# A change to a kernel

A Trainium2 kernel in Tile for eight cores. Each change is traced through the code before it is run; then its result is given, and at the end why.

## The inputs

From the reference program:

~~~python
kernel_name = 'mk_decoder_postln_d1_seqx_r4_97d4a1'
~~~

The reference program's inputs, by name, type and shape, before any split over the cores:

~~~text
x: bfloat16 [32, 128, 1024]
ctx_4096: bfloat16 [32, 128, 1024]
L0_attn_wq: bfloat16 [1024, 1024]
L0_attn_wk: bfloat16 [256, 1024]
L0_attn_wv: bfloat16 [256, 1024]
L0_attn_wo: bfloat16 [1024, 1024]
L0_xattn_weight: bfloat16 [128, 128, 3]
L0_ffn_A: bfloat16 [8, 16, 1024]
L0_ffn_B: bfloat16 [8, 1024, 16]
L0_ffn_Wr: bfloat16 [8, 1024]
L0_ffn_br: bfloat16 [8]
~~~

## The kernel

This version passes the check below.

~~~python
import math
import ml_dtypes
import numpy as np
from concourse import bass, mybir
from concourse.libnrt import PhysicalAddress, logical_to_physical_core_id
from concourse.kernels.custom_comms.operand import get_peer_info
B8 = ("core_a", "core_b", "hbm")
BF = mybir.dt.bfloat16
F32 = mybir.dt.float32
I32 = mybir.dt.int32
ACT = mybir.ActivationFunctionType
ALU = mybir.AluOpType
AX = mybir.AxisListType
ENG = mybir.EngineType
NB = 4
D = 1024
LN_EPS = 1e-5
COS_EPS = 1e-8
SCALE = 1.0 / math.sqrt(32.0)
HUGE = 3e38
SAFE = 1e18
G_BUFS = 9
HALVES = ((0, 0, 512), (1, 0, 512))
QUARTERS = ((0, 0, 256), (0, 256, 256), (1, 0, 256), (1, 256, 256))
def input_shard_spec():
    return {"x": (B8, None, None), "ctx_4096": (B8, None, None)}
def phys_of(logical):
    return PhysicalAddress.from_phys(logical_to_physical_core_id(logical))
def host_tables():
    ident = np.eye(128, dtype=np.float32)
    rot = np.zeros((128, 128), np.float32)
    for h in range(4):
        for d in range(16):
            rot[h * 32 + d, h * 32 + d + 16] = -1.0
            rot[h * 32 + d + 16, h * 32 + d] = 1.0
    up = np.arange(128)[None, :] >= np.arange(128)[:, None]
    mask_qk = np.where(up.T, HUGE, -HUGE).astype(np.float32)
    onehot = np.zeros((128, 64), np.float32)
    onehot[:, 31] = 1.0
    ones = np.ones((128, 128), np.float32)
    bf = np.concatenate([ident, rot.T, rot, mask_qk, ones, onehot], axis=1)
    inv = 1.0 / 10000.0 ** (np.arange(0, 32, 2, dtype=np.float32) / 32)
    fr = np.arange(128, dtype=np.float32)[:, None] * inv[None, :]
    emb = np.concatenate([fr, fr], axis=-1).T
    cs = np.concatenate([np.tile(np.cos(emb), (4, 1)), np.tile(np.sin(emb), (4, 1))], axis=1)
    return np.ascontiguousarray(bf.astype(ml_dtypes.bfloat16)), np.ascontiguousarray(cs.astype(np.float32))
def kernel(tc, ins, outs):
    nc = tc.nc
    x, ctx = ins["x"], ins["ctx_4096"]
    wq, wk, wv, wo = (ins["L0_attn_w" + s] for s in "qkvo")
    xw = ins["L0_xattn_weight"]
    fA, fB, fW, fb = (ins["L0_ffn_" + s] for s in ("A", "B", "Wr", "br"))
    out = outs[0]
    nc.scalar.preload_act_table_set("natural_log_exp_and_others")
    bf_np, cs_np = host_tables()
    bf_dram = nc.inline_tensor(bf_np, name="tab_bf")
    cs_dram = nc.inline_tensor(cs_np, name="tab_cs")
    with (
        tc.sbuf_pool(name="keep", bufs=1) as keep,
        tc.sbuf_pool(name="work", bufs=1) as work,
        tc.sbuf_pool(name="tiny", bufs=6) as tiny,
        tc.tile_pool(name="dram", bufs=1, space=bass.MemoryType.DRAM) as dram,
        tc.psum_pool(name="ps", bufs=1) as ps,
    ):
        replay = []
        def small(name):
            return ps.tile([128, 512], F32, tag="ol" if replay else "y", bufs=2 if replay else 4, name=name)
        def smallb(name):
            return ps.tile([128, 8, 128], BF, tag="y", bufs=4, name=name)
        def side(name, dtype=F32):
            return ps.tile([128, 512] if dtype == F32 else [128, 8, 128], dtype, tag="ol", bufs=2, name=name)
        def bank(name):
            return ps.tile([128, 512], F32, tag="sc", bufs=2, name=name)
        gath = [None, None, keep.tile([128, 7, D], BF, name="gath2")[:]]
        tails = [keep.tile([128, 7, D // 2], BF, name=f"tail{h}")[:] for h in range(2)]
        wr16 = dram.tile([16, D], BF, name="wr16")
        rnd = dram.tile([NB * D + 1], F32, name="rnd")
        simd = dram.tile([2, NB * D + 4], BF, name="simd")
        x_sb = keep.tile([128, NB, D], BF, name="x_sb")
        early = [keep.tile([128, 8 * D], BF, tag=f"early{k}", name=f"early{k}") for k in range(2)]
        wqT = early[0][:].rearrange("p (i c g m) -> p i c g m", i=8, c=2, g=4)
        xT = early[1][:, 0:4096].rearrange("p (i t) -> p i t", i=8)
        wkT = early[1][:, 4096:6144].rearrange("p (i t) -> p i t", i=8)
        wvT = early[1][:, 6144:8192].rearrange("p (i t) -> p i t", i=8)
        woT = keep.tile([128, 2, 4, D], BF, name="woT")
        kT = keep.tile([128, 2, 2, 512], BF, name="kT")
        V = keep.tile([128, NB, 256], BF, name="V")
        t1 = keep.tile([128, 2, 4, 512], BF, name="t1")
        t2 = keep.tile([128, 2, 4, 512], BF, name="t2")
        attnT = keep.tile([128, 2, 4, 512], BF, name="attnT")
        S = keep.tile([128, 3, NB, D], BF, name="S")
        AT = keep.tile([128, 8, 144], BF, name="AT")
        Bt = keep.tile([128, 128, 8], BF, name="Bt")
        Wc = keep.tile([128, 3, 128], BF, name="Wc")
        brow = keep.tile([1, 8], BF, name="brow")
        tb = keep.tile([128, 704], BF, name="tb")
        cs = keep.tile([128, 256], F32, name="cs")
        minus_half = keep.tile([128, 1], F32, name="minus_half")
        acc = keep.tile([128, NB, 12], F32, name="acc")
        flag = keep.tile([1, 1], I32, name="flag")
        x1 = [keep.tile([128, D], BF, name=f"x1_{b}") for b in range(NB)]
        x2 = [keep.tile([128, D], BF, name=f"x2_{b}") for b in range(NB)]
        ot = x1
        loT = [keep.tile([128, 128], BF, name=f"loT_{b}") for b in range(NB)]
        ident, rotT, rot, mask_qk, ones = (tb[:, i * 128:(i + 1) * 128] for i in range(5))
        onehot = tb[:, 640:704]
        cosb = cs[:, 0:128].unsqueeze(1).to_broadcast([128, 4, 128])
        sinb = cs[:, 128:256].unsqueeze(1).to_broadcast([128, 4, 128])
        def v4(ap):
            return ap.rearrange("p (b s) -> p b s", b=4)
        def bsl(b):
            return slice(b * 128, (b + 1) * 128)
        junk = keep.tile([128, 512], BF, name="junk")
        nc.vector.memset(junk[:], 0.0)
        nc.vector.memset(minus_half[:], -0.5)
        ln_eps = keep.tile([128, 1], F32, name="ln_eps")
        nc.vector.memset(ln_eps[:], LN_EPS)
        nc.sync.dma_start(out=tb[:, 0:128], in_=bf_dram[:, 0:128])
        for b in range(NB):
            nc.sync.dma_start(out=x_sb[:, b, :], in_=x[b, :, :])
        p = ps.tile([128, 512], F32, tag="ol", bufs=2, name="warm")
        for _ in range(9):
            nc.tensor.matmul(p[:], junk[:, 0:128], junk[:], start=True, stop=True)
        for c in range(2):
            nc.sync.dma_start_transpose(wkT[:, :, bsl(c)], wk[bsl(c), :])
        wq_parts = []
        def load_wq(c):
            for r in range(4):
                t = work.tile([128, D], BF, tag="g", bufs=G_BUFS, name="wqn")
                nc.sync.dma_start_transpose(t[:].rearrange("p (i o) -> p i o", i=8), wq[bsl(c * 4 + r), :])
                wq_parts.append(t)
        nc.sync.dma_start(out=cs[:], in_=cs_dram[:, :])
        nc.sync.dma_start(out=tb[:, 128:704], in_=bf_dram[:, 128:704])
        load_wq(0)
        for c in range(2):
            nc.sync.dma_start_transpose(wvT[:, :, bsl(c)], wv[bsl(c), :])
        e = [S[:, 0, b, :] for b in range(NB)]
        for b in range(NB):
            nc.sync.dma_start(out=e[b], in_=ctx[b, :, :])
        load_wq(1)
        for t in range(8):
            nc.sync.dma_start_transpose(woT[:, :, :, bsl(t)].rearrange("p c r o -> p (c r) o"), wo[bsl(t), :])
        xwn = work.tile([128, 128, 3], BF, name="xwn")
        nc.sync.dma_start(out=xwn[:], in_=xw[:, :, :])
        nc.sync.dma_start(out=brow[:], in_=fb[:].unsqueeze(0))
        for i in range(2):
            nc.sync.dma_start(out=wr16[i * 8:(i + 1) * 8, :], in_=fW[:, :])
        bn = work.tile([128, 8, 8, 16], BF, name="bn")
        nc.sync.dma_start(out=bn[:].rearrange("p h o r -> p h (o r)"),
                          in_=fB[:, :, :].rearrange("h (p o) r -> p h (o r)", o=8))
        nc.sync.dma_start_transpose(AT[:, :, 0:128], fA[:, :, :].rearrange("h r d -> (h r) d"))
        nc.sync.dma_start_transpose(AT[:, :, 128:144], wr16[:, :])
        for b in range(NB):
            p = smallb("xp")
            for i in range(8):
                nc.tensor.transpose(p[:, i, :], x_sb[:, b, bsl(i)], ident)
            (nc.scalar.copy if b % 2 else nc.vector.tensor_copy)(xT[:, :, bsl(b)], p[:])
        kps = []
        for c in range(2):
            p = small("kp")
            for i in range(8):
                nc.tensor.matmul(p[:], wkT[:, i, bsl(c)], xT[:, i, :], start=(i == 0), stop=(i == 7))
            kc = work.tile([128, 512], BF, tag="kc", bufs=2, name="kc")
            ks = work.tile([128, 512], BF, tag="ks", bufs=2, name="ks")
            nc.vector.tensor_mul(v4(kc[:]), v4(p[:]), cosb)
            nc.vector.tensor_mul(v4(ks[:]), v4(p[:]), sinb)
            kps.append((kc, ks))
        for c in range(2):
            kc, ks = kps[c]
            p1, p2 = small("k1"), small("k2")
            nc.tensor.matmul(p1[:], ident, kc[:], start=True, stop=False)
            nc.tensor.matmul(p1[:], rotT, ks[:], start=False, stop=True)
            nc.scalar.copy(kT[:, 0, c, :], p1[:])
            nc.tensor.matmul(p2[:], rot, kc[:], start=True, stop=False)
            nc.tensor.matmul(p2[:], ident, ks[:], start=False, stop=True)
            nc.scalar.copy(kT[:, 1, c, :], p2[:])
        def v_proj(b):
            p = small("vp")
            for i in range(8):
                nc.tensor.matmul(p[:, 0:256], xT[:, i, bsl(b)], wvT[:, i, :], start=(i == 0), stop=(i == 7))
            nc.scalar.copy(V[:, b, :], p[:, 0:256])
        def keep_warm(n):
            p = ps.tile([128, 512], F32, tag="ol", bufs=2, name="warm")
            for _ in range(n):
                nc.tensor.matmul(p[:], junk[:, 0:128], junk[:], start=True, stop=True)
        def q_proj(c, g):
            p = small("qp")
            for i in range(8):
                nc.tensor.matmul(p[:], wqT[:, i, c, g, :], xT[:, i, :], start=(i == 0), stop=(i == 7))
            nc.vector.tensor_mul(v4(t1[:, c, g, :]), v4(p[:]), cosb)
            nc.vector.tensor_mul(v4(t2[:, c, g, :]), v4(p[:]), sinb)
        def q_perm(c):
            for r in range(4):
                nc.vector.tensor_copy(wqT[:, :, c, :, r * 32:(r + 1) * 32],
                                      wq_parts[c * 4 + r][:].rearrange("p (i g d) -> p i g d", i=8, g=4))
        prods = []
        def products(b):
            e2, ed = S[:, 1, b, :], S[:, 2, b, :]
            prods.append((e2, ed))
            nc.scalar.activation(e2, e[b], ACT.Square)
            nc.vector.memset(ed[:, 0:1], 0.0)
            nc.vector.tensor_mul(ed[:, 1:D], e[b][:, 1:D], e[b][:, 0:D - 1])
        q_perm(0)
        for b in range(NB):
            products(b)
        for g in range(4):
            q_proj(0, g)
        probs = {}
        def att_scores(c, b, h):
            P = work.tile([128, 2, 4, 128], BF, tag="P", bufs=3, name="P")
            for j in range(2):
                r = h * 2 + j
                rs = slice(r * 32, (r + 1) * 32)
                sc = bank("sc")
                for v, t in ((0, t1), (1, t2)):
                    nc.tensor.matmul(v4(sc[:]), kT[rs, v, c, bsl(b)], t[rs, c, :, bsl(b)], start=(v == 0), stop=(v == 1))
                i = c * 4 + r
                nc.scalar.activation(P[:, j].rearrange("p g q -> p (g q)"), sc[:], ACT.Exp, scale=SCALE,
                                     accum_out=acc[:, b, i:i + 1])
                nc.gpsimd.affine_select(out=P[:, j], in_=P[:, j], pattern=[[0, 4], [1, 128]], compare_op=ALU.is_ge,
                                        fill=0.0, base=0, channel_multiplier=-1)
            probs[c, b, h] = P
        def att_values(c, b, h):
            P = probs.pop((c, b, h))
            ol = ps.tile([128, 2, 2, 128], F32, tag="ol", bufs=2, name="ol")
            for u in (1, 0):
                for j in range(2):
                    hv = (c * 4 + h * 2 + j) * 32
                    lhs = ones[:, 0:32] if u else V[:, b, hv:hv + 32]
                    for g in range(4):
                        nc.tensor.matmul(ol[g * 32:(g + 1) * 32, u, j, :], lhs, P[:, j, g, :],
                                         start=True, stop=True)
            lr = work.tile([128, 2, 128], F32, tag="lr", name="lr")
            nc.scalar.activation(lr[:], ol[:, 1], ACT.Ln)
            rr = work.tile([128, 2, 128], F32, tag="rr", bufs=2, name="rr")
            nc.scalar.activation(rr[:], lr[:], ACT.Exp, scale=-1.0, accum_out=acc[:, b, 8 + c * 2 + h:9 + c * 2 + h])
            nc.vector.tensor_mul(attnT[:, c, h * 2:h * 2 + 2, bsl(b)], ol[:, 0], rr[:])
        def attention_true_max(c, b):
            bs, cd = bass.ds(b * 128, 128), bass.ds(c, 1)
            tt = work.tile([128, 2, 4, 128], BF, tag="g", bufs=G_BUFS, name="tt")
            kv = work.tile([128, 3, 128], BF, tag="kc", bufs=2, name="kv")
            for v, t in ((0, t1), (1, t2)):
                nc.vector.tensor_copy(tt[:, v], t[:, cd, :, bs].rearrange("p o g s -> p (o g) s"))
            nc.vector.tensor_copy(kv[:, 0:2, :], kT[:, :, cd, bs].rearrange("p v o s -> p (v o) s"))
            nc.vector.tensor_copy(kv[:, 2, :], V[:].rearrange("p b n -> p (b n)")[:, bass.ds(b * 256 + c * 128, 128)])
            ol = bank("olm")
            for r in range(4):
                rs = slice(r * 32, (r + 1) * 32)
                s = side("sm")
                for g in range(4):
                    for v in range(2):
                        nc.tensor.matmul(s[:, bsl(g)], tt[rs, v, g, :], kv[rs, v, :], start=(v == 0), stop=(v == 1))
                sm = work.tile([128, 4, 128], F32, tag="g", bufs=G_BUFS, name="sm")
                nc.vector.tensor_tensor(sm[:], v4(s[:]), mask_qk.unsqueeze(1).to_broadcast([128, 4, 128]), ALU.min)
                m = tiny.tile([128, 4], F32, tag="m", name="m")
                nc.vector.tensor_reduce(m[:], sm[:], axis=AX.X, op=ALU.max)
                nm = tiny.tile([128, 4], F32, tag="nmx", name="nmx")
                nc.vector.tensor_scalar(nm[:], m[:], -SCALE, None, ALU.mult)
                pm = work.tile([128, 4, 128], BF, tag="P", bufs=3, name="pm")
                z = tiny.tile([128, 4], F32, tag="zx", name="zx")
                for g in range(4):
                    nc.scalar.activation(pm[:, g, :], sm[:, g, :], ACT.Exp, bias=nm[:, g:g + 1], scale=SCALE,
                                         accum_out=z[:, g:g + 1])
                rz = tiny.tile([128, 4], F32, tag="rzx", name="rzx")
                nc.vector.reciprocal(rz[:], z[:])
                nc.vector.tensor_mul(pm[:], pm[:], rz[:].unsqueeze(2).to_broadcast([128, 4, 128]))
                pt = side("pt", BF)
                for g in range(4):
                    nc.tensor.transpose(pt[:, g, :], pm[:, g, :], ident)
                pts = work.tile([128, 512], BF, tag="ks", bufs=2, name="pts")
                nc.vector.tensor_copy(v4(pts[:]), pt[:, 0:4, :])
                for g in range(4):
                    nc.tensor.matmul(ol[g * 32:(g + 1) * 32, bsl(r)], kv[:, 2, rs], pts[:, bsl(g)],
                                     start=True, stop=True)
            nc.vector.tensor_copy(attnT[:, cd, :, bs].rearrange("p o r s -> p (o r) s"), v4(ol[:]))
        live = {}
        def stats(key, h):
            d = live[key]
            if "st" not in d:
                d["st"] = tiny.tile([128, 2, 6], F32, tag="st", name="st")
            nc.vector.bn_stats(d["st"][:, h, :], d["y"][h][:])
        def norm_scale(key, on_act=False):
            d = live[key]
            if "mv" not in d:
                d["mv"] = tiny.tile([128, 2], F32, tag="mv", name="mv")
                d["rs"] = tiny.tile([128, 1], F32, tag="rs", name="rs")
            nc.vector.bn_aggr(d["mv"][:], d["st"][:])
            lv = tiny.tile([128, 1], F32, tag="lv", name="lv")
            d["nb_on"] = nc.vector if on_act else nc.gpsimd
            if on_act:
                nc.scalar.activation(lv[:], d["mv"][:, 1:2], ACT.Ln, bias=ln_eps[:])
                nc.scalar.activation(d["rs"][:], lv[:], ACT.Exp, scale=-0.5)
                return
            nc.vector.tensor_scalar(lv[:], d["mv"][:, 1:2], LN_EPS, None, ALU.add)
            nc.gpsimd.tensor_tensor(d["rs"][:], lv[:], minus_half[:], ALU.pow)
        def norm_apply(key, dst, cuts=HALVES, on_act=False):
            d = live.pop(key)
            mv, rs, y = d["mv"], d["rs"], d["y"]
            nb = tiny.tile([128, 1], F32, tag="nb", name="nb")
            d["nb_on"].tensor_scalar(nb[:], mv[:, 0:1], rs[:], -1.0, ALU.mult, ALU.mult)
            for k, (h, c0, n) in enumerate(cuts):
                src, to = y[h][:, c0:c0 + n], dst[:, h * 512 + c0:h * 512 + c0 + n]
                if k % 2 == 0 and not on_act:
                    nc.vector.tensor_scalar(to, src, mv[:, 0:1], rs[:], ALU.subtract, ALU.mult)
                else:
                    nc.scalar.activation(to, src, ACT.Identity, bias=nb[:], scale=rs[:])
        def stage_a(b, step):
            key = ("A", b)
            if step in "xy":
                h = "xy".index(step)
                d = live.setdefault(key, {"y": []})
                if h == 1:
                    stats(key, 0)
                if len(d["y"]) == h:
                    d["y"].append(small("y1"))
                y = d["y"][h]
                hs = slice(h * 512, (h + 1) * 512)
                nc.tensor.matmul(y[:], ident, x_sb[:, b, hs], start=True, stop=False)
                for i in range(8):
                    nc.tensor.matmul(y[:], attnT[:, i // 4, i % 4, bsl(b)], woT[:, i // 4, i % 4, hs],
                                     start=False, stop=(i == 7))
            elif step == "m":
                stats(key, 1)
                norm_scale(key, on_act=b == NB - 1)
            else:
                norm_apply(key, x1[b])
        def stage_b(b, step):
            key = ("B", b)
            if step == "x":
                if key not in live:
                    y = [small("y2a"), small("y2b")]
                    g = [work.tile([128, D], BF, tag="g", bufs=G_BUFS, name=f"g{k}") for k in range(3)]
                    live[key] = {"y": y, "g": g}
                y, g = live[key]["y"], live[key]["g"]
                nc.vector.tensor_mul(g[1][:], x1[b][:], S[:, 1, b, :])
                for h in range(2):
                    hs = slice(h * 512, (h + 1) * 512)
                    nc.tensor.matmul(y[h][:], ident, x1[b][:, hs], start=True, stop=False)
                for h in range(2):
                    hs = slice(h * 512, (h + 1) * 512)
                    nc.tensor.matmul(y[h][:], Wc[:, 1, :], g[1][:, hs], start=False, stop=False)
                for k in (0, 2):
                    eng = nc.gpsimd if k == 2 and b >= 2 else nc.vector
                    eng.tensor_mul(g[k][:], x1[b][:], S[:, k, b, :])
            elif step == "y":
                y, g = live[key]["y"], live[key]["g"]
                for h in range(2):
                    a0 = 1 if h == 0 else 0
                    a1 = 512 if h == 0 else 511
                    nc.tensor.matmul(y[h][:, a0:512], Wc[:, 0, :], g[0][:, h * 512 + a0 - 1:h * 512 + 511],
                                     start=False, stop=False)
                    nc.tensor.matmul(y[h][:, 0:a1], Wc[:, 2, :], g[2][:, h * 512 + 1:h * 512 + 1 + a1],
                                     start=False, stop=True)
            elif step == "m":
                stats(key, 0)
                stats(key, 1)
                norm_scale(key, on_act=b >= 1)
            else:
                norm_apply(key, x2[b])
        def stage_c(b, step):
            key = ("C", b)
            if step == "x":
                p = side("x2p", BF)
                for i in range(8):
                    nc.tensor.transpose(p[:, i, :], x2[b][:, bsl(i)], ident)
                if key not in live:
                    live[key] = work.tile([128, D], BF, tag="g", bufs=G_BUFS, name="x2T")
                x2T = live[key]
                if b < NB - 1:
                    nc.scalar.copy(x2T[:].rearrange("p (i s) -> p i s", i=8), p[:])
                else:
                    nc.vector.tensor_copy(v4(x2T[:, 0:512]), p[:, 0:4, :])
                    nc.scalar.copy(v4(x2T[:, 512:1024]), p[:, 4:8, :])
            elif step == "y":
                x2T = live[key]
                f = side("f1")
                for i in range(8):
                    nc.tensor.matmul(f[:, 0:136], x2T[:, bsl(i)], AT[:, i, 0:136], start=(i == 0), stop=False)
                nc.tensor.matmul(f[:, 128:136], ones[0:1, :], brow[:], start=False, stop=True)
                nm = tiny.tile([128, 1], F32, tag="nm", name="nm")
                nc.vector.tensor_reduce(nm[:], f[:, 128:136], axis=AX.X, op=ALU.max, negate=True)
                ex = tiny.tile([128, 8], F32, tag="ex", name="ex")
                z = tiny.tile([128, 1], F32, tag="z", name="z")
                nc.scalar.activation(ex[:], f[:, 128:136], ACT.Exp, bias=nm[:], accum_out=z[:])
                live[key] = f, ex, z
            else:
                f, ex, z = live.pop(key)
                rz = tiny.tile([128, 1], F32, tag="rz", name="rz")
                nc.vector.reciprocal(rz[:], z[:])
                lo_ = work.tile([128, 8, 16], BF, tag="lo", bufs=2, name="lo")
                nc.vector.scalar_tensor_tensor(lo_[:], f[:, 0:128].rearrange("p (h r) -> p h r", h=8), rz[:],
                                               ex[:].unsqueeze(2).to_broadcast([128, 8, 16]), ALU.mult, ALU.mult)
                p = side("lop", BF)
                nc.tensor.transpose(p[:, 0, :], lo_[:].rearrange("p h r -> p (h r)"), ident)
                nc.vector.tensor_copy(loT[b][:], p[:, 0, :])
        def stage_e(b, step):
            key = ("E", b)
            if step == "w":
                if key not in live:
                    live[key] = {"y": [small("y3a"), small("y3b")] if b == NB - 1 else [bank("y3a"), bank("y3b")]}
                for h in range(2):
                    hs = slice(h * 512, (h + 1) * 512)
                    nc.tensor.matmul(live[key]["y"][h][:], ident, x2[b][:, hs], start=True, stop=False)
            elif step == "x":
                for h in range(2):
                    hs = slice(h * 512, (h + 1) * 512)
                    nc.tensor.matmul(live[key]["y"][h][:], loT[b][:], Bt[:].rearrange("p a b -> p (a b)")[:, hs],
                                     start=False, stop=True)
            elif step == "m":
                stats(key, 0)
                stats(key, 1)
                norm_scale(key, on_act=True)
            else:
                norm_apply(key, ot[b], cuts=QUARTERS if b == NB - 1 else HALVES, on_act=b < 2)
        def guard():
            lm = tiny.tile([128, 1], F32, tag="lm", name="lm")
            nc.vector.tensor_reduce(lm[:], acc[:], axis=AX.XY, op=ALU.max)
            bad = tiny.tile([128, 1], BF, tag="bad", name="bad")
            nc.vector.tensor_scalar(bad[:], lm[:], SAFE, None, ALU.is_gt)
            pf = ps.tile([128, 512], F32, tag="ol", bufs=2, name="pf")
            nc.tensor.matmul(pf[0:1, 0:1], ones[:, 0:1], bad[:], start=True, stop=True)
            nc.vector.tensor_copy(flag[:], pf[0:1, 0:1])
        sims = {}
        def column_sums():
            pss = sims["pss"] = small("pss")
            for j in range(2):
                for q in range(8):
                    for b in range(NB):
                        nc.tensor.matmul(pss[b * 32:(b + 1) * 32, j * 128:(j + 1) * 128], onehot[:, 31 - q:63 - q],
                                         prods[b][j][:, bsl(q)], start=(q == 0 and j == 0), stop=(q == 7),
                                         skip_group_check=True)
        def similarities():
            pss = sims["pss"]
            ss = work.tile([128, 256], F32, name="ss")
            nc.vector.tensor_copy(ss[:], pss[:, 0:256])
            lg = work.tile([128, 128], F32, name="lg")
            nc.vector.tensor_scalar(lg[:], ss[:, 0:128], COS_EPS * COS_EPS, None, ALU.max)
            nc.scalar.activation(lg[:], lg[:], ACT.Ln)
            rn = work.tile([128, 128], F32, name="rn")
            nc.scalar.activation(rn[:], lg[:], ACT.Exp, scale=-0.5)
            rns = work.tile([128, 128], F32, name="rns")
            nc.gpsimd.memset(rns[:], 0.0)
            zz = work.tile([1, 2], F32, name="zz")
            nc.gpsimd.memset(zz[:], 0.0)
            zb = work.tile([1, 8], BF, name="zb")
            nc.gpsimd.memset(zb[:], 0.0)
            nc.sync.dma_start(out=rnd[0:1].unsqueeze(0), in_=zz[:, 0:1])
            nc.sync.dma_start(out=simd[:, 0:1].rearrange("j o -> o j"), in_=zb[:, 0:2])
            nc.sync.dma_start(out=simd[:, NB * D + 1:NB * D + 4].unsqueeze(0),
                              in_=zb[:, 0:6].rearrange("o (j f) -> o j f", j=2))
            def flat(t, off, b):
                return t[off + b * D:off + (b + 1) * D].rearrange("(q t) -> q t", t=128)
            for b in range(NB):
                nc.sync.dma_start(out=flat(rnd, 1, b), in_=rn[b * 32:b * 32 + 8, :])
            for b in range(NB):
                nc.sync.dma_start(out=rns[b * 32:b * 32 + 8, :], in_=flat(rnd, 0, b))
            sim = work.tile([128, 2, 128], BF, name="sim")
            tmp = work.tile([128, 2, 128], F32, name="tmp")
            nc.gpsimd.tensor_mul(tmp[:, 1, :], ss[:, 0:128], rn[:])
            nc.gpsimd.tensor_mul(sim[:, 1, :], tmp[:, 1, :], rn[:])
            nc.gpsimd.tensor_mul(tmp[:, 0, :], ss[:, 128:256], rn[:])
            nc.gpsimd.tensor_mul(sim[:, 0, :], tmp[:, 0, :], rns[:])
            for b in range(NB):
                nc.sync.dma_start(out=simd[:, 1 + b * D:1 + (b + 1) * D].rearrange("j (q t) -> q j t", t=128),
                                  in_=sim[b * 32:b * 32 + 8])
            for k in (1, 0, 2):
                lo = 0
                for j in range(3):
                    hi = next((c for c in range(128) if (3 * c + k) // 128 > j), 128)
                    off = 2 - k + (1 if j == 2 else 0)
                    src = simd[j % 2, off:off + NB * D]
                    nc.sync.dma_start(out=S[lo:hi, k, :, :].rearrange("p b f -> p (b f)"),
                                      in_=src.partition_broadcast(hi - lo))
                    lo = hi
        def small_weights():
            bn2 = work.tile([128, 8, 8, 16], BF, name="bn2")
            nc.vector.tensor_copy(bn2[:], bn[:].rearrange("p h o r -> p o h r"))
            p = smallb("bp")
            for i in range(8):
                nc.tensor.transpose(p[:, i, :], bn2[:, i].rearrange("p h r -> p (h r)"), ident)
            nc.vector.tensor_scalar(Bt[:].rearrange("p a b -> p b a"), p[:], 16.0, None, ALU.mult)
            p = smallb("xwp")
            for k in range(3):
                nc.tensor.transpose(p[:, k, :], xwn[:, :, k], ident)
            nc.vector.tensor_copy(Wc[:], p[:, 0:3, :])
        done = []
        def run(text):
            for t in text.split():
                done.append(t)
                kind, n = t[0], int(t[1])
                if kind in "SP":
                    (att_scores if kind == "S" else att_values)(n, int(t[2]), "ab".index(t[3]))
                elif kind in "ABCE":
                    {"A": stage_a, "B": stage_b, "C": stage_c, "E": stage_e}[kind](n, t[2])
                elif kind == "Q":
                    q_proj(1, n)
                elif kind == "Y":
                    column_sums()
                elif kind == "G":
                    guard()
                elif kind == "T":
                    similarities()
                elif kind == "W":
                    small_weights()
                elif kind == "V":
                    v_proj(n)
                elif kind == "J":
                    keep_warm(n)
        q_perm(1)
        def finish(b):
            parts = [(b, 0, gath[b])] if b < NB - 1 else [(b, 0, tails[0]), (b + 1, 512, tails[1])]
            for arm in tc.SwitchCoreId(engines=[ENG.Pool, ENG.SP], n=128):
                r = arm.logical % 8
                if r == 0:
                    if b == 0:
                        cc.wait_entry_barrier(synchronizes=gath + tails)
                    ov = out[:, :, :].rearrange("(r b) p f -> b p r f", b=NB)
                    for _, lo, g in parts:
                        hi = lo + D // len(parts)
                        nc.sync.dma_start(out=ov[b, :, 0, lo:hi], in_=ot[b][:, lo:hi])
                    inc = 0
                    for q in range(1, 8):
                        peer = get_peer_info(phys_of(arm.logical + q), arm.pa)
                        inc += peer.peer_dma_mask.bit_count()
                    for k, lo, g in parts:
                        cc.wait_inc(cc.sems[k], inc, acquire=[g])
                        nc.sync.dma_start(out=ov[b, :, 1:8, lo:lo + D // len(parts)], in_=g)
                else:
                    peer = get_peer_info(arm.pa, phys_of(arm.logical - r))
                    for k, lo, g in parts:
                        cc.remote_dma(g[:, r - 1, :], ot[b][:, lo:lo + D // len(parts)], remote_sem=cc.sems[k],
                                      pid=peer.peer_pid, routing_id=peer.peer_routing_id,
                                      dma_engine_mask=peer.peer_dma_mask)
        def check_sums():
            fv = nc.values_load(flag[0:1, 0:1], min_val=0, max_val=128)
            with tc.If(fv > 0):
                with tc.For_i(0, NB, 1, hint_engines=()) as b:
                    with tc.For_i(0, 2, 1, hint_engines=()) as c:
                        attention_true_max(c, b)
                replay.append(True)
                run(" ".join(sorted((t for t in done if t[0] in "ABCE"), key=lambda t: (t[1], t[0]))))
                replay.pop()
        with tc.manual_schedule(engines={ENG.PE}):
            run("V0 S00a Y0 T0 V1 S00b V2 P00a S01a V3 P00b Q0 S01b P01a Q1 Q2 P01b S02a Q3")
            for b in range(2):
                t = keep.tile([128, 8 * D], BF, tag=f"early{b}", name=f"gath{b}")
                gath[b] = t[:, 0:7 * D].rearrange("p (r f) -> p r f", r=7)
            with tc.collective(replica_groups=[list(range(8))], shared_outs=gath + tails, sems=5) as cc:
                run("S02b P02a S10a W0 P02b S10b J2 P10a S11a J2 P10b S11b A0x P11a S12a A0y P11b S12b A0m A1x P12a "
                    "S03a A0n A1y P12b S03b B0x A1m P03a S13a B0y A1n P03b S13b A2x B0m P13a B0n A2y P13b B1x A2m C0x G0 B1y A2n")
                check_sums()
                run("C0y A3x B1m B1n C0z E0w E0x E0m C1x B2x E0n")
                finish(0)
                run("C1y B2y B2m A3y C1z E1w E1x B2n A3m E1m C2x A3n E1n")
                finish(1)
                run("B3x C2y B3y C2z E2w E2x E2m B3m E2n B3n")
                finish(2)
                run("J1 C3x C3y E3w J1 C3z J1 E3x E3m E3n")
                finish(3)
~~~

## The check

Each version is built for the chip and then run in the instruction-level simulator with its race detector on. The run must end, and the outputs must be finite and agree with the reference within bounds. A version can fail by a data race, a semaphore race, a deadlock, NaN or inf, wrong values, a read of memory that it has not written, or a refusal by the build. The simulator fills memory that was never written with NaN and refuses most reads of bytes that still belong to an earlier tile. Tile gives a tile its slot at its first write; tiles of one tag take their slots in the order in which the code first writes them, while other ready work may be reordered; a deadlock over slots is found when the kernel is built.

## Change 1, to the kernel above

~~~diff
--- before.py
+++ after.py
@@ -243,6 +243,7 @@
                 nc.vector.tensor_copy(tt[:, v], t[:, cd, :, bs].rearrange("p o g s -> p (o g) s"))
             nc.vector.tensor_copy(kv[:, 0:2, :], kT[:, :, cd, bs].rearrange("p v o s -> p (v o) s"))
             nc.vector.tensor_copy(kv[:, 2, :], V[:].rearrange("p b n -> p (b n)")[:, bass.ds(b * 256 + c * 128, 128)])
+            sm = work.tile([128, 4, 128], F32, tag="g", bufs=G_BUFS, name="sm")
             ol = bank("olm")
             for r in range(4):
                 rs = slice(r * 32, (r + 1) * 32)
@@ -250,7 +251,6 @@
                 for g in range(4):
                     for v in range(2):
                         nc.tensor.matmul(s[:, bsl(g)], tt[rs, v, g, :], kv[rs, v, :], start=(v == 0), stop=(v == 1))
-                sm = work.tile([128, 4, 128], F32, tag="g", bufs=G_BUFS, name="sm")
                 nc.vector.tensor_tensor(sm[:], v4(s[:]), mask_qk.unsqueeze(1).to_broadcast([128, 4, 128]), ALU.min)
                 m = tiny.tile([128, 4], F32, tag="m", name="m")
                 nc.vector.tensor_reduce(m[:], sm[:], axis=AX.X, op=ALU.max)
@@ -326,23 +326,32 @@
                 norm_apply(key, x1[b])
         def stage_b(b, step):
             key = ("B", b)
+            if step in "gx":
+                if key not in live:
+                    live[key] = {"g": [work.tile([128, D], BF, tag="g", bufs=G_BUFS, name=f"g{k}") for k in range(3)],
+                                 "early": step == "g"}
+                g = live[key]["g"]
+                if step == "g" or not live[key]["early"]:
+                    nc.vector.tensor_mul(g[1][:], x1[b][:], S[:, 1, b, :])
             if step == "x":
-                if key not in live:
-                    y = [small("y2a"), small("y2b")]
-                    g = [work.tile([128, D], BF, tag="g", bufs=G_BUFS, name=f"g{k}") for k in range(3)]
-                    live[key] = {"y": y, "g": g}
-                y, g = live[key]["y"], live[key]["g"]
-                nc.vector.tensor_mul(g[1][:], x1[b][:], S[:, 1, b, :])
+                if "y" not in live[key]:
+                    live[key]["y"] = [small("y2a"), small("y2b")]
+                y = live[key]["y"]
                 for h in range(2):
                     hs = slice(h * 512, (h + 1) * 512)
                     nc.tensor.matmul(y[h][:], ident, x1[b][:, hs], start=True, stop=False)
                 for h in range(2):
                     hs = slice(h * 512, (h + 1) * 512)
                     nc.tensor.matmul(y[h][:], Wc[:, 1, :], g[1][:, hs], start=False, stop=False)
-                for k in (0, 2):
-                    eng = nc.gpsimd if k == 2 and b >= 2 else nc.vector
-                    eng.tensor_mul(g[k][:], x1[b][:], S[:, k, b, :])
-            elif step == "y":
+            if step == "h" or step == "x" and not live[key]["early"]:
+                g = live[key]["g"]
+                nc.vector.tensor_mul(g[0][:], x1[b][:], S[:, 0, b, :])
+                cut = D if b < 2 else 0 if b == 2 else 514
+                if cut > 0:
+                    nc.vector.tensor_mul(g[2][:, 0:cut], x1[b][:, 0:cut], S[:, 2, b, 0:cut])
+                if cut < D:
+                    nc.gpsimd.tensor_mul(g[2][:, cut:D], x1[b][:, cut:D], S[:, 2, b, cut:D])
+            if step == "y":
                 y, g = live[key]["y"], live[key]["g"]
                 for h in range(2):
                     a0 = 1 if h == 0 else 0
@@ -355,7 +364,7 @@
                 stats(key, 0)
                 stats(key, 1)
                 norm_scale(key, on_act=b >= 1)
-            else:
+            elif step == "n":
                 norm_apply(key, x2[b])
         def stage_c(b, step):
             key = ("C", b)
@@ -547,13 +556,13 @@
                 gath[b] = t[:, 0:7 * D].rearrange("p (r f) -> p r f", r=7)
             with tc.collective(replica_groups=[list(range(8))], shared_outs=gath + tails, sems=5) as cc:
                 run("S02b P02a S10a W0 P02b S10b J2 P10a S11a J2 P10b S11b A0x P11a S12a A0y P11b S12b A0m A1x P12a "
-                    "S03a A0n A1y P12b S03b B0x A1m P03a S13a B0y A1n P03b S13b A2x B0m P13a B0n A2y P13b B1x A2m C0x G0 B1y A2n")
+                    "S03a A0n A1y P12b S03b B0x A1m P03a S13a B0y A1n P03b S13b A2x B0m P13a B0n A2y P13b B1x A2m C0x G0 B1y A2n B2g")
                 check_sums()
-                run("C0y A3x B1m B1n C0z E0w E0x E0m C1x B2x E0n")
+                run("C0y A3x B1m B1n B2h C0z E0w E0x E0m C1x A3y E0n")
                 finish(0)
-                run("C1y B2y B2m A3y C1z E1w E1x B2n A3m E1m C2x A3n E1n")
+                run("C1y B2x B2y C1z E1w E1x A3m B2m E1m A3n B2n E1n")
                 finish(1)
-                run("B3x C2y B3y C2z E2w E2x E2m B3m E2n B3n")
+                run("B3x B3y C2x C2y B3m B3n C2z J1 C3x E2w E2x E2m C3y E2n")
                 finish(2)
-                run("J1 C3x C3y E3w J1 C3z J1 E3x E3m E3n")
+                run("E3w J1 C3z J1 E3x E3m E3n")
                 finish(3)
~~~

### Trace

1. The diff, hunk by hunk.
- `attention_true_max`: `sm` (work, tag `g`, 2048 B per partition) is created once before `ol`, not once per `r`.
- `stage_b`: new steps `g` and `h`, an `"early"` key, PSUM tiles `y2a/y2b` (tag `y`) created separately, and `g[2]` split at `cut` between VectorE and GpSimd.
- `stage_b` tail: `else` becomes `elif step == "n"`.
- `run` strings: `B2g` before `check_sums()`, `B2h` after it; `B2x`, `A3y`, `C2x`, `C3x`, `E2w`, `E3w` and others move. Tags `y` (4), `ol` (2), `sc` (2) and `g` (9) are touched.

2. Hoisted `sm`. Does r=1 overwrite scores that ScalarE still reads? Trip r=0: VectorE writes `sm` with `ALU.min`, `tensor_reduce` reads it, four `ACT.Exp` read `sm[:, g, :]`. Trip r=1: `tensor_tensor(sm[:], ...)` writes the same tile. Tile tracks WAR on tile accesses and places the wait, so r=1's write follows the four exps of r=0; r=3 is alike. PE order per trip is scores, transposes, `ol` matmuls, and the scores of r=1 go to a fresh `side("sm")` without needing `sm` itself. No cycle appears; the cost is overlap only.

3. Branches of `stage_b`, by step.
- B0x: `"x" in "gx"`, key absent, so `g` is made with `early` False; `g[1]` is written; `y` is made; identity and `Wc[:,1]` matmuls; then `not early` leads to `g[0]`, and `cut = D` writes all of `g[2]` on VectorE. None of y/m/n matches.
- B2g: `early` True, `g[1]` written, no `y`. The `h` test is `step == "h" or (step == "x" and not early)`, false.
- B2h: skips the `gx` block, writes `g[0]`, and `cut = 0` puts all 1024 columns of `g[2]` on GpSimd.
- B2x: `early` True skips the product; `"y" not in live[key]` makes the PSUM pair; no second write of `g[0]`.
- B2n: only `norm_apply`, which pops the key; nothing reads `live[key]` after the pop.
- B3x: `early` False, `cut = 514`.
Each path writes `g[0..2]` exactly once before its `y` step.

4. The split at 514. Do the `Wc[:,2]` matmuls read a gap? h=0, `a1 = 512`: reads columns 1 to 512, all in `0:514`. h=1, `a1 = 511`: reads 513 to 1023, of which 513 is VectorE's and 514 to 1023 GpSimd's. The slices `0:cut` and `cut:D` meet. The two writes are disjoint and the reader depends on both through Tile's tracking. GpSimd's operands `x1`, `S`, `g[2]` are all SBUF bf16; offset 514 × 2 = 1028 B is element aligned. The engine pair shares a port, which the Trainium skill, on SBUF, describes as blocking and not corruption.

5. `B2g` ahead of its inputs? It reads `x1[2]`, written by A2n just before in the same string, and `S[:, 1, 2, :]`, written by the k=1 DMAs of `T0`. Both are tracked writes that precede it in code. `B2h` reads `S[:, 0, ...]` and `S[:, 2, ...]` from the same routine. Written before read in each case.

6. The replay in `check_sums`. `done` now contains `B2g`; does the replay corrupt block 2? Sorted by (block, kind), stable, the list is A0x A0y A0m A0n B0x B0y B0m B0n C0x, A1x A1y A1m A1n B1x B1y, A2x A2y A2m A2n B2g. On B2g the key is live with `early` True, so `g[1]` is recomputed from the corrected `x1[2]` into the same tile. Without this `g[1]` would be stale; with it, B2x reads the right product. `g[0]` and `g[2]` are made in B2h after the If, from the corrected `x1[2]`. B1x finds its key live with `early` False and with `"y"` present, so it rewrites its own `g` and restarts `y` with `start=True`. B0x finds its key popped and makes new tiles; `small` gives tag `ol` in replay. Both control-flow outcomes leave the same state in `live`: B1 with `y` and `g`, C0 with `x2T`, B2 with `g` and no `y`.

7. Tag `g`, 9 slots, around the If. The three B2 tiles are called at B2g, but a slot is taken at first write, so only `g[1]` holds one. At the If: B1's tiles 3 (replayed), C0's `x2T` 1, B2's `g[1]` 1, total 5. The loop adds `tt` 1 and `sm` 1: 7. Earlier, 4 live plus `tt` plus four `sm` could make 9. The replay's B0 adds 3 after the loop's tiles retire: 8; even with the loop's two still held it would be 10 only until their last readers finish, and those readers do not wait for B0's products' slots. No cycle.
After the If, once C0y has read C0's `x2T`: B2's `g[0]`, `g[2]` give 3, `x2T` of C1 1, B3's 3, `x2T` of C2 and C3 2: 9 even with no release among them. Closed by the count and by C0y, which frees C0's `x2T` and needs no `g` slot.

8. Tag `y`, 4 banks, PE in fixed order. At the If, B1 holds 2. A3x takes one; A3y the fourth, or one freed by B1n. B2x needs 2: with A3 holding 2, B1's must be free. B1m and B1n read B1's banks after B1y, already issued on PE, and need no later PE work. So B2x gets them. A3m, A3n free A3's pair; B2m, B2n free B2's. B3x needs 2: A3n is needed anyway for `x1[3]`. E3w needs 2: B2n is before it in code and depends only on B2y. Could B2m wait on a PE instruction behind it? B2m needs only `y` and tiny slots. Closed.

9. Tag `ol`, 2 banks, in the tail: C2x `x2p`, C2y `f1`, C2z `lop`, J1 `warm`, C3x `x2p`, C3y `f1`, J1 `warm`, C3z `lop`, J1 `warm`.
- `lop` of C2 needs the `x2p` slot, freed by ACT's copy, which C2y already required.
- `warm` needs `f1`'s slot; its last reader is `scalar_tensor_tensor`, which feeds `lo_` and so precedes the `lop` transpose on PE.
- C3x takes a slot freed by `loT` copy or by `warm`; C3y the other.
- `warm` after E3w takes C3's `x2p` slot, freed before C3y's matmuls; C3z's `lop` takes `f1` or `warm`, and the `f1` read comes first.
Each wait is on something whose PE inputs precede it. In the middle run, C0y, C0z, C1x, C1y, C1z follow the same alternation, with `pf` freed by the `flag` copy.

10. Tag `sc`, 2 banks. E0w, E1w, E2w each take 2; E0n precedes E1w and E1n precedes E2w in code, neither needing later PE work. E3 uses `small`. `olm` in the If retires before E0w.

11. Producers for the moved PE work. C1x reads `x2[1]` (B1n, earlier). C2x reads `x2[2]`: B2n is in the previous string. C3x reads `x2[3]`: B3n precedes it. E2w and E2x read `x2[2]` and `loT[2]` (C2z before). E3x reads `loT[3]` (C3z before). `ot = x1`: E2n overwrites `x1[2]` after B2g, B2h and B2x have read it, with WAR tracked. E1n precedes `finish(1)`, E2n precedes `finish(2)`.

12. Collective part. `finish` is untouched and its `cc.sems[k]`, `inc` and `gath`/`tails` pairs keep their order 0 to 4. Tiny tags with 6 buffers gain no extra long-held tile: A3's `st` is written at A3y, with at most E0, E1, B2 beside it before A3m.

13. Weighing. No fault was found. The riskiest new access is B2's `g[1]`, computed before the conditional that may rewrite `x1[2]`; it closes because `done` holds `B2g` and the replay filter `t[0] in "ABCE"` runs it again after A2n. Second is the PE-ordered demand for `y` banks at B2x, closed by B1n. The forecast is that the version passes.

Verdict before the run: it passes the check (chance of passing: 92 in 100).

### Result

The version passed the check.

## Why change 1 passed

A near version deadlocked:

~~~text
concourse.bass_interp.DeadlockException: Deadlock detected!
Tile tt_1300 (needed by I-1286, BassTileLoopBlock from kernel.py::546) is waiting for a slot of tag 'g' of pool 'work' (bufs=9); only 5 of that tag's slots are held (by g0_1222, g1_1223, g1_1268, g2_1224, x2T_1250), but this control-flow block can't start until as many are free as its body uses.
If the tiles on a line above must be live at the same time, raise bufs= for their tag or give some of them another tag.
Core 0 deadlocked waiting for tile slot tt_1300 (space=SB, bytes=262144, tag=Some("g_work_99")) in instruction I-1286
[cut]
~~~

From that version to this one:

~~~diff
--- before.py
+++ after.py
@@ -244,4 +244,5 @@
             nc.vector.tensor_copy(kv[:, 0:2, :], kT[:, :, cd, bs].rearrange("p v o s -> p (v o) s"))
             nc.vector.tensor_copy(kv[:, 2, :], V[:].rearrange("p b n -> p (b n)")[:, bass.ds(b * 256 + c * 128, 128)])
+            sm = work.tile([128, 4, 128], F32, tag="g", bufs=G_BUFS, name="sm")
             ol = bank("olm")
             for r in range(4):
@@ -251,5 +252,4 @@
                     for v in range(2):
                         nc.tensor.matmul(s[:, bsl(g)], tt[rs, v, g, :], kv[rs, v, :], start=(v == 0), stop=(v == 1))
-                sm = work.tile([128, 4, 128], F32, tag="g", bufs=G_BUFS, name="sm")
                 nc.vector.tensor_tensor(sm[:], v4(s[:]), mask_qk.unsqueeze(1).to_broadcast([128, 4, 128]), ALU.min)
                 m = tiny.tile([128, 4], F32, tag="m", name="m")
~~~

The deciding place is pool `work`, tag `g`, 9 slots, at the loop inside `check_sums()`. `B2g` makes `g[1]` of block 2 live across that control flow, because `B2x` reads it later. The near version's message lists five held tiles: `g0_1222`, `g1_1223`, `g2_1224`, `x2T_1250` and `g1_1268`, which match B1's three, C0's `x2T` and B2's `g[1]`. That leaves 4 free.

The rule comes from the message: the block "can't start until as many are free as its body uses". In the near version the body of `attention_true_max` writes `tt` and a fresh `sm` for each of four `r`, so it uses 5. 5 + 5 = 10 exceeds 9, and the later readers that would free the five cannot run first. Without `B2g` the count was 4 + 5 = 9, which is how the original kernel fitted with the same per-`r` line.

The hoisted `sm = work.tile([128, 4, 128], F32, tag="g", bufs=G_BUFS, name="sm")` reduces the body to 2, so 5 + 2 = 7. Reuse over `r` is safe since Tile tracks the `ALU.min` write against the earlier `ACT.Exp` reads. The body's count of 5 is inferred from the code; the message prints only the five held tiles.

On a chip. No chip run of this version is shown, and a pass in the simulator leaves that open.

The trace in hindsight. The forecast was right. Step 7 decided it: five tiles held at the If, plus `tt` and one `sm`, "7", against 9 slots, and it noted that the old form with four `sm` came to 9 with only 4 live. It did not add that old form to the new five, 10, nor name the block-entry rule that the message prints. Step 6 covers the other risk: `B2g` sits in `done`, so the replay recomputes `g[1]`. The pass settles the `y` and `ol` bank orders of steps 8 and 9 for the build and simulator. Whether the simulated inputs took the `fv > 0` arm is not shown, so the replay's values rest on the code.

To carry over. When a change keeps a tile live across a Tile control-flow block whose body does not use it, add the tag's held tiles that the body does not use to all the slots that the block's body uses, and count a tile made in an unrolled Python loop once per trip.
